# A change to a kernel

A Trainium2 kernel in raw Bass. Each change is traced through the code before it is run; then its result is given, and at the end why.

## The inputs

From the reference program:

~~~python
kernel_name = 'mk_adj_preln_d1_adj_512_a08dc8'
_drawn_inputs = setup_inputs
def setup_inputs(seed: int = 0):
    np.random.seed(seed)
    _w = jnp.asarray
    def _rec_inputs():
        import jax
        import jax.numpy as jnp
        _gk = jax.random.key(seed)
        x = -0.0002928 + 1 * jax.random.normal(jax.random.fold_in(_gk, 1), (8, 2048, 512), jnp.float32)
        _a = jax.random.bernoulli(jax.random.fold_in(_gk, 2), 0.00195312, (8, 2048, 2048))
        _a = jnp.logical_or(_a, jnp.swapaxes(_a, -1, -2))
        _a = jnp.logical_or(_a, jnp.eye(2048, dtype=bool))
        adj = _a.astype(jnp.int32)
        return x, adj
    x, adj = _rec_inputs()
    def _L0_gnn_setup():
        import jax, jax.numpy as jnp
        import numpy as np
        NEG_SLOPE = 0.2
        key = jax.random.key(seed)
        k1, k2, k3, k4, k5 = jax.random.split(key, 5)
        B, N, H = (8, 1024, 512)
        node_features = jax.random.normal(k1, (B, N, H), dtype=jnp.float32)
        adjacency_matrix = jax.random.randint(k2, (B, N, N), 0, 2, dtype=jnp.int32)
        scale = 1.0 / np.sqrt(2 * H)
        attn_w_src = jax.random.uniform(k3, (H,), jnp.float32, -scale, scale)
        attn_w_dst = jax.random.uniform(k4, (H,), jnp.float32, -scale, scale)
        attn_b = jax.random.uniform(k5, (1,), jnp.float32, -scale, scale)
        return {'node_features': node_features, 'adjacency_matrix': adjacency_matrix, 'attn_w_src': attn_w_src, 'attn_w_dst': attn_w_dst, 'attn_b': attn_b}
    _L0_gnn_all = _L0_gnn_setup()
    _L0_gnn_in = {k: v for k, v in _L0_gnn_all.items() if k in ('attn_w_src', 'attn_w_dst', 'attn_b', )}
    del _L0_gnn_all
    return {
        "x": x,
        "adj": adj,
        "L0_gnn_attn_w_src": _L0_gnn_in["attn_w_src"],
        "L0_gnn_attn_w_dst": _L0_gnn_in["attn_w_dst"],
        "L0_gnn_attn_b": _L0_gnn_in["attn_b"],
    }
def setup_inputs(seed=0):
    import zlib
    import numpy as np
    out = dict(_drawn_inputs(seed))
    spreads = {}
    factors = {}
    for name, (base, spread) in spreads.items():
        noise = np.random.default_rng([zlib.crc32(name.encode()), seed]).standard_normal(out[name].shape)
        drawn = base * np.exp(spread * noise) if base else spread * noise
        out[name] = jnp.asarray(drawn.astype(out[name].dtype))
    for name, factor in factors.items():
        out[name] = (out[name] * factor).astype(out[name].dtype)
    return out
~~~

## The kernel

This version passes the check below. Parts that the changes do not touch are left out, as marked.

~~~python
from contextlib import ExitStack
import concourse.bass as bass
from concourse import mybir
F32 = mybir.dt.float32
F16 = mybir.dt.float16
BF16 = mybir.dt.bfloat16
I32 = mybir.dt.int32
ALU = mybir.AluOpType
ACT = mybir.ActivationFunctionType
AX = mybir.AxisListType
P = 128
SLOPE = 0.2
STEEP = 1.0 - SLOPE
EPS = 1e-5
P_SCALE = 4096.0
H_SCALE = 512.0
TINY = 2.0 ** -60
ROW_SCALE = 2.0 ** -65
LOWEST = -3.0e38
class Batch:
    def __init__(self, index, units, tiles, quarters, rows, slot, first=False, last=False):
        self.index, self.units, self.tiles, self.quarters, self.rows = index, units, tiles, quarters, rows
        self.slot = slot
        self.first = first
        self.last = last
def gnn_layer(nc, x, adj, w_src, w_dst, attn_b, out):
    B, N, H = x.shape
    T = N // P
    WIDE = 4
    Q = T // WIDE
    I = WIDE * P
    STEPS = Q * T
    MAIN = 460
    REST = H - MAIN
    HC = H + 2
    AHEAD = 2
# ... lines 37 to 39 left out
    row_scratch = nc.dram_tensor("row_scratch", [B, 2 * T * P], F32, kind="Internal").ap()
    HALVES = 2
    PER_QUARTER = 6
    NORM_STEP = [T * (t // PER_QUARTER) + 1 + 2 * (t % PER_QUARTER) for t in range(T)]
    SUM_STEP = [s + 3 if s % T < T - 5 else s + 5 for s in NORM_STEP]
    ROWS_STEP = SUM_STEP[-1] + 2
    D_MIN_STEP = (Q - 1) * T
    MASK_STEP = [[q * T + 3 * k for k in range(WIDE)] for q in range(Q)]
    TOP_STEP = [[[s + 1 + h for h in range(HALVES)] for s in MASK_STEP[q]] for q in range(Q)]
    MASK_STEP[Q - 1][0] = D_MIN_STEP - 2
    GATE_STEP = [TOP_STEP[q][WIDE - 1][HALVES - 1] for q in range(Q)]
    nc.disable_value_cache = True
    with ExitStack() as ctx:
        def sb(name, shape, dt):
            return ctx.enter_context(nc.sbuf_tensor(name, shape, dt))
        def ps(name, shape, dt):
            return ctx.enter_context(nc.psum_tensor(name, shape, dt))
        def sem(name):
            return ctx.enter_context(nc.semaphore(name))
# ... lines 59 to 61 left out
        h_hi = sb("h_hi", [P, 2, T, HC], F16)
        h_lo = sb("h_lo", [P, 2, T, HC], F16)
# ... lines 64 to 66 left out
        h_full = sb("h_full", [P, 2, H], F32)
        prod = sb("prod", [P, 2, H], F32)
        prod_junk = sb("prod_junk", [P, 2, H], BF16)
        max_junk = sb("max_junk", [P, N], BF16)
# ... lines 71 to 74 left out
        d_row = sb("d_row", [P, N], F32)
        s_row = sb("s_row", [P, 2, I], F32)
        w_src_b = sb("w_src_b", [P, H], F32)
        w_dst_b = sb("w_dst_b", [P, H], F32)
        bias_b = sb("bias_b", [P, 1], F32)
        bias_steep = sb("bias_steep", [P, 1], F32)
        ident_f = sb("ident_f", [P, P], F32)
        ident_b = sb("ident_b", [P, P], BF16)
        ident_i = sb("ident_i", [P, P], I32)
        stats = sb("stats", [P, 2, 6], F32)
        mean_var = sb("mean_var", [P, 2, 2], F32)
        var_eps = sb("var_eps", [P, 1], F32)
        minus_half = sb("minus_half", [P, 1], F32)
        rstd = sb("rstd", [P, 2], F32)
        shift = sb("shift", [P, 2], F32)
        mean_rstd = sb("mean_rstd", [P, 1], F32)
        dots = sb("dots", [P, 2 * T], F32)
# ... lines 92 to 111 left out
        acc = ps("acc", [P, WIDE, 512], F32)
# ... lines 113 to 115 left out
        weights_loaded = sem("weights_loaded")
        adj_loaded = [sem(f"adj_loaded{i}") for i in range(2)]
        x_norm_loaded = [sem(f"x_norm_loaded{i}") for i in range(4)]
        x_res_loaded = [sem(f"x_res_loaded{i}") for i in range(WIDE)]
        stored = [sem(f"stored{i}") for i in range(WIDE)]
        rows_written = sem("rows_written")
        d_row_loaded = sem("d_row_loaded")
        s_row_loaded = [sem(f"s_row_loaded{i}") for i in range(2)]
        const_step = sem("const_step")
        consts_ready = sem("consts_ready")
        bias_scaled = sem("bias_scaled")
        stats_raw = sem("stats_raw")
        stats_ready = sem("stats_ready")
# ... lines 129 to 131 left out
        shift_ready = sem("shift_ready")
        h_full_ready = sem("h_full_ready")
        h_hi_ready = sem("h_hi_ready")
        h_lo_ready = sem("h_lo_ready")
        prod_ready = sem("prod_ready")
        dot_ready = sem("dot_ready")
        rows_turned = sem("rows_turned")
        rows_ready = sem("rows_ready")
        d_min_ready = sem("d_min_ready")
        lift_raw_ready = sem("lift_raw_ready")
        lift_ready = sem("lift_ready")
        s_steep_ready = sem("s_steep_ready")
        d_steep_ready = sem("d_steep_ready")
# ... lines 145 to 147 left out
        part_ready = sem("part_ready")
# ... lines 149 to 168 left out
        x_added = [sem(f"x_added{w}") for w in range(WIDE)]
        def known_below(n, limit):
            return isinstance(n, int) and n < limit
        def batch_at(n):
            return Batch(n, STEPS * n, T * n, Q * n, N * n, n % 2, n == 0, n == B - 1)
        def over_batches(eng, body):
            with eng.Fori(0, B // 2 - 1) as pair:
                held = [eng.snap(pair * (2 * c)) for c in (1, STEPS, T, Q, N)]
                b0, b1, b2 = (Batch(*(h + c * k for h, c in zip(held, (1, STEPS, T, Q, N))), k % 2)
                              for k in range(3))
                body(b0, b1)
                body(b1, b2)
            body(batch_at(B - 2), batch_at(B - 1))
            body(batch_at(B - 1), None)
        first = batch_at(0)
        block = ctx.enter_context(nc.Block())
        def norm_products(eng, nb, t):
            n = nb.tiles + t
            eng.wait_ge(h_full_ready, n + 1)
            for v, w in enumerate((w_dst_b, w_src_b)):
                if not known_below(n, 1):
                    eng.wait_ge(dot_ready, 2 * n - 1 + v)
                eng.tensor_tensor(prod[:, v, :], h_full[:, t % 2, :], w[:, :], ALU.mult).then_inc(prod_ready, 1)
        def norm_low(eng, nb, t):
            eng.wait_ge(h_hi_ready, nb.tiles + t + 1)
            eng.tensor_tensor(h_lo[:, nb.slot, t, 0:H], h_full[:, t % 2, :], h_hi[:, nb.slot, t, 0:H],
                              ALU.subtract).then_inc(h_lo_ready, 1)
        @block.sync
        def _(sp):
            def load_x_norm(b, i):
                if not (b.first and i < 4):
                    sp.wait_ge(h_full_ready, b.tiles + i - 3)
                sp.dma_start(x_norm[:, i % 4, :], x_rows[bass.ds(b.rows + P * i, P), :]) \
                    .then_inc(x_norm_loaded[i % 4], 16)
            def load_adj(b, i):
                if not (b.first and i < 2):
                    sp.wait_ge(mask_ready, b.tiles + i - 1)
                sp.dma_start(adj_int[:, i % 2, :], adj_rows[bass.ds(b.rows + P * i, P), :]) \
                    .then_inc(adj_loaded[i % 2], 16)
            def wait_result(g, w):
                if w % 2 == 0:
                    sp.wait_ge(acc_read[w], g + 2)
                else:
                    sp.wait_ge(x_added[w], g + 1)
                sp.wait_ge(rest_added, g + 2)
            def load_x_res(b, q):
                for w in range(WIDE):
                    if not (b.first and q == 0):
                        wait_result(b.quarters + q - 1, w)
                    sp.dma_start(x_res[:, w, :], x_rows[bass.ds(b.rows + I * q + P * w, P), :]) \
                        .then_inc(x_res_loaded[w], 16)
            def store(b, q):
                for w in range(WIDE):
                    wait_result(b.quarters + q, w)
                    sp.dma_start(out_rows[bass.ds(b.rows + I * q + P * w, P), :], out_sb[:, w, :]) \
                        .then_inc(stored[w], 16)
            def write_rows(nb):
                sp.wait_ge(rows_ready, nb.index + 1)
                sp.dma_start(row_scratch[bass.ds(nb.index, 1), :].rearrange("a (r p) -> (a r) p", p=P), rows_sb[:, :]) \
                    .then_inc(rows_written, 16)
            def load_d_row(nb):
                sp.wait_ge(d_top_ready, nb.quarters)
                sp.wait_ge(rows_written, 16 * (nb.index + 1))
                sp.dma_start(d_row[:, :], row_scratch[bass.ds(nb.index, 1), 0:N].partition_broadcast(P)) \
                    .then_inc(d_row_loaded, 16)
            def load_s_row(b, q):
                if not (b.first and q == 0):
                    sp.wait_ge(score_ready, b.units + T * (q - 1) + 1)
                sp.wait_ge(rows_written, 16 * (b.index + 1))
                sp.dma_start(s_row[:, q % 2, :],
                             row_scratch[bass.ds(b.index, 1), N + I * q:N + I * (q + 1)].partition_broadcast(P)) \
                    .then_inc(s_row_loaded[q % 2], 16)
            sp.dma_start(w_src_b[:, :], w_src.rearrange("(a h) -> a h", a=1).partition_broadcast(P)) \
                .then_inc(weights_loaded, 16)
            sp.dma_start(w_dst_b[:, :], w_dst.rearrange("(a h) -> a h", a=1).partition_broadcast(P)) \
                .then_inc(weights_loaded, 16)
            sp.dma_start(bias_b[:, :], attn_b.rearrange("(a h) -> a h", a=1).partition_broadcast(P)) \
                .then_inc(weights_loaded, 16)
            for t in range(T):
                load_x_norm(first, t)
                if t == 4:
                    load_adj(first, 0)
                    load_adj(first, 1)
            load_adj(first, 2)
            load_adj(first, 3)
            write_rows(first)
            load_d_row(first)
            load_s_row(first, 0)
            for i in range(T, T + 4):
                load_x_norm(first, i)
            for i in range(WIDE, WIDE + 2):
                load_adj(first, i)
            load_x_res(first, 0)
            def steps(b, after):
                for s in range(STEPS):
                    q = s // T
                    for p in range(Q):
                        for k in range(WIDE):
                            i = WIDE * (p + 1) + k + 2
                            if s == MASK_STEP[p][k] and (i < T or after):
                                load_adj(b, i)
                    if s % T == 1 and q > 0:
                        store(b, q - 1)
                        load_x_res(b, q)
                    for t in range(T):
                        if s == NORM_STEP[t] + 2 and after and (t + 4 < T or not after.last):
                            load_x_norm(after, t + 4)
                    if s == ROWS_STEP and after:
                        write_rows(after)
                        load_d_row(after)
                    if s == q * T + 10 and q < Q - 1:
                        load_s_row(b, q + 1)
                    if s == (Q - 1) * T + 10 and after:
                        load_s_row(after, 0)
                store(b, Q - 1)
                if after:
                    load_x_res(after, 0)
# ... lines 286 to 289 left out
        def _(pool):
            nc.gpsimd.memset(ident_f[:, :], 0.0).then_inc(const_step, 1)
            nc.gpsimd.memset(minus_half[:, :], -0.5).then_inc(consts_ready, 1)
            nc.gpsimd.memset(row_mul[:, :], STEEP).then_inc(const_step, 1)
            pool.wait_ge(const_step, 2)
            nc.gpsimd.memset(row_mul[0:T, :], ROW_SCALE).then_inc(consts_ready, 1)
            nc.gpsimd.affine_select(out=ident_f[:, :], in_=ident_f[:, :], compare_op=ALU.not_equal, fill=1.0,
                                    base=0, pattern=[[-1, P]], channel_multiplier=1).then_inc(const_step, 1)
            pool.wait_ge(const_step, 3)
            nc.gpsimd.tensor_copy(ident_b[:, :], ident_f[:, :]).then_inc(consts_ready, 1)
            nc.gpsimd.tensor_copy(ident_i[:, :], ident_f[:, :]).then_inc(consts_ready, 1)
            nc.gpsimd.memset(h_hi[:, :, :, H:HC], H_SCALE).then_inc(consts_ready, 1)
            pool.wait_ge(weights_loaded, 48)
            pool.nop(nofuse=True)
            nc.gpsimd.tensor_scalar(bias_steep[:, :], bias_b[:, :], STEEP, None, ALU.mult).then_inc(bias_scaled, 1)
            pool.wait_ge(bias_scaled, 1)
            nc.gpsimd.tensor_copy(row_add[:, :], bias_steep[0:2 * T, :]).then_inc(bias_scaled, 1)
            pool.wait_ge(bias_scaled, 2)
            nc.gpsimd.memset(row_add[0:T, :], 0.0).then_inc(consts_ready, 1)
            pool.wait_ge(consts_ready, 6)
            def norm_scalars(nb, t):
                n = nb.tiles + t
                pool.wait_ge(stats_ready, n + 1)
                pool.nop(nofuse=True)
                nc.gpsimd.tensor_scalar(var_eps[:, :], mean_var[:, t % 2, 1:2], EPS, H_SCALE ** -2,
                                        ALU.add, ALU.mult).then_inc(var_ready, 1)
                if not known_below(n, 2):
                    pool.wait_ge(h_full_ready, n - 1)
                pool.wait_ge(var_ready, n + 1)
                nc.gpsimd.tensor_tensor(rstd[:, t % 2:t % 2 + 1], var_eps[:, :], minus_half[:, :],
                                        ALU.pow).then_inc(rstd_ready, 1)
                pool.wait_ge(rstd_ready, n + 1)
                nc.gpsimd.tensor_tensor(mean_rstd[:, :], mean_var[:, t % 2, 0:1], rstd[:, t % 2:t % 2 + 1],
                                        ALU.mult).then_inc(mean_rstd_ready, 1)
                pool.wait_ge(mean_rstd_ready, n + 1)
                pool.nop(nofuse=True)
                nc.gpsimd.tensor_scalar(shift[:, t % 2:t % 2 + 1], mean_rstd[:, :], -1.0, None,
                                        ALU.mult).then_inc(shift_ready, 1)
            def batch_scalars(nb):
                pool.wait_ge(d_min_ready, nb.index + 1)
                pool.nop(nofuse=True)
                nc.gpsimd.tensor_scalar(lift_raw[:, :], d_min[:, :], -SLOPE / ROW_SCALE, 1.0,
                                        ALU.mult, ALU.add).then_inc(lift_raw_ready, 1)
                if not nb.first:
                    pool.wait_ge(gate_ready, nb.quarters)
                    pool.wait_ge(exp_bias_ready, nb.index)
                pool.wait_ge(lift_raw_ready, nb.index + 1)
                pool.nop(nofuse=True)
                nc.gpsimd.tensor_scalar(lift[:, :], lift_raw[:, :], 1.0, None, ALU.max).then_inc(lift_ready, 1)
                pool.wait_ge(dot_ready, 2 * nb.tiles + 2 * T)
                pool.nop(nofuse=True)
                nc.gpsimd.tensor_scalar(s_steep[:, :], dots[:, T:2 * T], STEEP, bias_steep[:, 0:1],
                                        ALU.mult, ALU.add).then_inc(s_steep_ready, 1)
            def fix_adj(nb, q, k):
                t = WIDE * q + k
                pool.wait_ge(adj_loaded[k % 2], 8 * nb.tiles + 16 * (t // 2 + 1))
                nc.gpsimd.tensor_tensor(adj_int[:, k % 2, t * P:(t + 1) * P], adj_int[:, k % 2, t * P:(t + 1) * P],
                                        ident_i[:, :], ALU.add).then_inc(adj_fixed, 1)
            def gates(nb, q):
                g = nb.quarters + q
                pool.wait_ge(d_top_ready, g + 1)
                pool.nop(nofuse=True)
                nc.gpsimd.tensor_scalar(d_max[:, :], d_top[:, :], TINY, 1.0 / ROW_SCALE,
                                        ALU.add, ALU.mult).then_inc(d_max_ready, 1)
                pool.wait_ge(d_max_ready, g + 1)
                pool.wait_ge(s_steep_ready, nb.index + 1)
                pool.nop(nofuse=True)
                nc.gpsimd.tensor_scalar(w_low[:, :], d_max[:, :], SLOPE, None, ALU.mult).then_inc(w_parts_ready, 1)
                nc.gpsimd.tensor_scalar(w_high[:, :], d_max[:, :], STEEP, None, ALU.mult).then_inc(w_parts_ready, 1)
                pool.wait_ge(w_parts_ready, 2 * (g + 1))
                nc.gpsimd.tensor_tensor(w_sum[:, :], w_high[:, :], s_steep[:, WIDE * q:WIDE * (q + 1)],
                                        ALU.add).then_inc(w_sum_ready, 1)
                pool.wait_ge(w_sum_ready, g + 1)
                pool.nop(nofuse=True)
                nc.gpsimd.tensor_scalar(w_pos[:, :], w_sum[:, :], 0.0, None, ALU.max).then_inc(w_pos_ready, 1)
                pool.wait_ge(w_pos_ready, g + 1)
                nc.gpsimd.tensor_tensor(w_max[:, :], w_low[:, :], w_pos[:, :], ALU.add).then_inc(w_max_ready, 1)
                pool.wait_ge(w_max_ready, g + 1)
                pool.wait_ge(lift_ready, nb.index + 1)
                pool.nop(nofuse=True)
                if not known_below(g, 1):
                    pool.wait_ge(gate_diag_ready, g)
                    pool.nop(nofuse=True)
                nc.gpsimd.tensor_scalar(gate[:, :], w_max[:, :], lift[:, 0:1], -1.0 / TINY,
                                        ALU.add, ALU.mult).then_inc(gate_ready, 1)
            def add_x(b, q, w):
                g = b.quarters + q
                pool.wait_ge(acc_read[w], g + 2)
                pool.wait_ge(x_res_loaded[w], 16 * g + 16)
                nc.gpsimd.tensor_tensor(out_sb[:, w, 0:MAIN], out_sb[:, w, 0:MAIN], x_res[:, w, 0:MAIN],
                                        ALU.add).then_inc(x_added[w], 1)
            for t in range(T):
                norm_scalars(first, t)
            for k in range(WIDE):
                fix_adj(first, 0, k)
            batch_scalars(first)
            gates(first, 0)
            def steps(b, after):
                for s in range(STEPS):
                    q = s // T
                    for p in range(Q):
                        nq, nb = (p + 1, b) if p < Q - 1 else (0, after)
                        if nb:
                            for k in range(WIDE):
                                if s == max(MASK_STEP[p][k] - 2, 0):
                                    fix_adj(nb, nq, k)
                            if s == GATE_STEP[p]:
                                gates(nb, nq)
                    if s % T == 0 and q > 0:
                        add_x(b, q - 1, 1)
                        add_x(b, q - 1, 3)
                    if after:
                        done = NORM_STEP.index(s - 2) if s - 2 in NORM_STEP else None
                        if done is not None:
                            norm_products(pool, after, done)
                        if s in NORM_STEP:
                            norm_scalars(after, NORM_STEP.index(s))
                        if done is not None:
                            norm_low(pool, after, done)
                        if s == D_MIN_STEP:
                            batch_scalars(after)
                add_x(b, Q - 1, 1)
                add_x(b, Q - 1, 3)
            over_batches(pool, steps)
        @block.scalar
        def _(act):
            def normalise(nb, t):
                n = nb.tiles + t
                act.wait_ge(x_norm_loaded[t % 4], 4 * nb.tiles + 16 * (t // 4 + 1))
                act.wait_ge(shift_ready, n + 1)
                if not known_below(n, 2):
                    act.wait_ge(h_lo_ready, n - 1)
                nc.scalar.activation(h_full[:, t % 2, :], x_norm[:, t % 4, :], ACT.Relu,
                                     bias=shift[:, t % 2:t % 2 + 1],
                                     scale=rstd[:, t % 2:t % 2 + 1]).then_inc(h_full_ready, 1)
                act.wait_ge(h_full_ready, n + 1)
                if not nb.first:
                    act.wait_ge(unit_done, nb.units - STEPS + 1)
                nc.scalar.activation(h_hi[:, nb.slot, t, 0:H], h_full[:, t % 2, :],
                                     ACT.Copy).then_inc(h_hi_ready, 1)
            def sum_products(nb, t):
                n = nb.tiles + t
                for v in range(2):
                    act.wait_ge(prod_ready, 2 * n + v + 1)
                    if t == 0 and v == 0 and not nb.first:
                        act.wait_ge(rows_turned, nb.index)
                        act.wait_ge(s_steep_ready, nb.index)
                        act.wait_ge(d_steep_ready, nb.index)
                        act.wait_ge(exp_bias_ready, nb.index)
                    nc.scalar.activation(prod_junk[:, v, :], prod[:, v, :], ACT.Copy, scale=1.0 / H_SCALE,
                                         accum_out=dots[:, v * T + t:v * T + t + 1]).then_inc(dot_ready, 1)
            def set_exp_bias(nb):
                if not nb.first:
                    act.wait_ge(prob_ready, nb.units)
                act.wait_ge(lift_ready, nb.index + 1)
                act.wait_ge(dot_ready, 2 * nb.tiles + 2 * T)
                nc.scalar.activation(exp_bias[:, :], dots[:, 0:T], ACT.Identity,
                                     bias=lift[:, 0:1]).then_inc(exp_bias_ready, 1)
            def probabilities(b, s):
                u = b.units + s
                j = s % T
                act.wait_ge(score_ready, u + 1)
                if s == 0:
                    act.wait_ge(exp_bias_ready, b.index + 1)
                nc.scalar.activation(prob[:, s % 2, :], score[:, s % 2, :], ACT.Exp,
                                     bias=exp_bias[:, j:j + 1]).then_inc(prob_ready, 1)
                act.wait_ge(prob_ready, u + 1)
                nc.scalar.activation(prob_hi[:, s % 4, :], prob[:, s % 2, :], ACT.Copy,
                                     scale=P_SCALE).then_inc(prob_hi_ready, 1)
            def scale_result(b, q, w):
                g = b.quarters + q
                act.wait_ge(inv_ready, g + 1)
                act.wait_ge(stored[w], 16 * g + 16)
                if w < WIDE - 1:
                    act.wait_ge(acc_ready, (WIDE - 1) * g + w + 1)
                else:
                    act.wait_ge(unit_done, b.units + T * (q + 1))
                nc.scalar.activation(out_sb[:, w, 0:MAIN], acc[:, w, 0:MAIN], ACT.Copy,
                                     scale=inv_sum[:, w:w + 1]).then_inc(acc_read[w], 1)
            for t in range(T + 1):
                if t < T:
                    normalise(first, t)
                if t > 0:
                    sum_products(first, t - 1)
            set_exp_bias(first)
            for s in range(AHEAD):
                probabilities(first, s)
            def steps(b, after):
                for s in range(STEPS):
                    a = s + AHEAD
                    if a == STEPS and after:
                        set_exp_bias(after)
                    if s % T == T - 1:
                        scale_result(b, s // T, 1)
                    if a < STEPS or after:
                        probabilities(b if a < STEPS else after, a % STEPS)
                    if after:
                        for t in range(T):
                            if s == NORM_STEP[t] + 2:
                                normalise(after, t)
                            if s == SUM_STEP[t]:
                                sum_products(after, t)
                    if s % T == T - 1:
                        scale_result(b, s // T, 3)
            over_batches(act, steps)
        @block.vector
        def _(dve):
            def norm_stats(nb, t):
                n = nb.tiles + t
                dve.wait_ge(x_norm_loaded[t % 4], 4 * nb.tiles + 16 * (t // 4 + 1))
                nc.vector.bn_stats(stats[:, t % 2, :], x_norm[:, t % 4, :]).then_inc(stats_raw, 1)
            def norm_mean_var(nb, t):
                n = nb.tiles + t
                dve.wait_ge(stats_raw, n + 1)
                if not known_below(n, 2):
                    dve.wait_ge(shift_ready, n - 1)
                dve.nop(nofuse=True)
                nc.vector.bn_aggr(mean_var[:, t % 2, :], stats[:, t % 2, :]).then_inc(stats_ready, 1)
            def take_rows(nb):
                dve.wait_ge(consts_ready, 6)
                dve.wait_ge(rows_turned, nb.index + 1)
                if not nb.first:
                    dve.wait_ge(rows_written, 16 * nb.index)
                nc.vector.tensor_scalar(rows_sb[:, :], rows_ps[0:2 * T, 0:P], row_mul[:, 0:1], row_add[:, 0:1],
                                        ALU.mult, ALU.add).then_inc(rows_ready, 1)
            def take_d_min(nb):
                dve.wait_ge(d_row_loaded, 16 * (nb.index + 1))
                if not nb.first:
                    dve.wait_ge(lift_raw_ready, nb.index)
                nc.vector.tensor_reduce(d_min[:, :], d_row[:, :], AX.X, ALU.min).then_inc(d_min_ready, 1)
            def make_mask(nb, q, k):
                g = nb.quarters + q
                dve.wait_ge(adj_fixed, nb.tiles + WIDE * q + k + 1)
                if not known_below(g, 2):
                    dve.wait_ge(mask_turned, T * (g - 1) + 1)
                nc.vector.tensor_scalar(mask[:, q % 2, k, :], adj_int[:, k % 2, :], 0.0, TINY,
                                        ALU.is_equal, ALU.max).then_inc(mask_ready, 1)
            def search_mask(nb, q, k, h):
                n = nb.tiles + WIDE * q + k
                g = nb.quarters + q
                cols = slice(h * N // HALVES, (h + 1) * N // HALVES)
                if h == 0:
                    dve.wait_ge(mask_ready, n + 1)
                    dve.wait_ge(d_row_loaded, 16 * (nb.index + 1))
                if not known_below(n, 1):
                    dve.wait_ge(part_ready, HALVES * n)
                if k == 0 and not known_below(g, 1):
                    dve.wait_ge(d_top_ready, g)
                dve.nop(nofuse=True)
                nc.vector.tensor_tensor_reduce(max_junk[:, cols], d_row[:, cols], mask[:, q % 2, k, cols], 1.0,
                                               LOWEST, ALU.subtract, ALU.max,
                                               d_part[:, h, k:k + 1]).then_inc(part_ready, 1)
            def join_parts(nb, q):
                g = nb.quarters + q
                dve.wait_ge(part_ready, HALVES * WIDE * (g + 1))
                if not known_below(g, 1):
                    dve.wait_ge(d_max_ready, g)
                nc.vector.tensor_tensor(d_top[:, :], d_part[:, 0, :], d_part[:, 1, :],
                                        ALU.max).then_inc(d_top_ready, 1)
            def set_d_steep(nb):
                if not nb.first:
                    dve.wait_ge(score_ready, nb.units)
                dve.wait_ge(dot_ready, 2 * nb.tiles + 2 * T)
                nc.vector.tensor_scalar(d_steep[:, :], dots[:, 0:T], -STEEP, None,
                                        ALU.mult).then_inc(d_steep_ready, 1)
            def scores(b, s):
                u = b.units + s
                q, j = s // T, s % T
                if s == 0:
                    dve.wait_ge(d_steep_ready, b.index + 1)
                if j == 0:
                    dve.wait_ge(s_row_loaded[q % 2], 8 * b.quarters + 16 * (q // 2 + 1))
                dve.wait_ge(mask_turned, u + 1)
                nc.vector.scalar_tensor_tensor(score[:, s % 2, :], s_row[:, q % 2, :], d_steep[:, j:j + 1],
                                               gate_ps[s % 2][:, 0:I], ALU.max, ALU.add).then_inc(score_ready, 1)
            def low_halves(b, s):
                u = b.units + s
                dve.wait_ge(prob_hi_ready, u + 1)
                nc.vector.scalar_tensor_tensor(prob_lo[:, s % 4, :], prob[:, s % 2, :], P_SCALE,
                                               prob_hi[:, s % 4, :], ALU.mult,
                                               ALU.subtract).then_inc(prob_lo_ready, 1)
            def take_rest(b, q):
                g = b.quarters + q
                dve.wait_ge(rest_ready, g + 1)
                dve.wait_ge(rest_added, g + 1)
                for w in range(1, WIDE, 2):
                    dve.wait_ge(acc_read[w], g + 1)
                columns = acc_rest[:, 0:WIDE * (REST + 1)].rearrange("p (w c) -> p w c", w=WIDE)
                nc.vector.reciprocal(inv_sum[:, :], columns[:, :, REST]).then_inc(inv_ready, 1)
                nc.vector.tensor_copy(rest_sb[:, :, :], columns[:, :, 0:REST]).then_inc(rest_read, 1)
            def finish(b, q, w):
                g = b.quarters + q
                dve.wait_ge(acc_ready, (WIDE - 1) * g + w + 1)
                dve.wait_ge(inv_ready, g + 1)
                dve.wait_ge(x_res_loaded[w], 16 * g + 16)
                dve.wait_ge(stored[w], 16 * g + 16)
                nc.vector.scalar_tensor_tensor(out_sb[:, w, 0:MAIN], acc[:, w, 0:MAIN], inv_sum[:, w:w + 1],
                                               x_res[:, w, 0:MAIN], ALU.mult, ALU.add).then_inc(acc_read[w], 1)
            def finish_rest(b, q):
                g = b.quarters + q
# ... lines 590 to 598 left out
            def diagonals(nb, q):
                g = nb.quarters + q
                dve.wait_ge(gate_ready, g + 1)
                if not known_below(g, 2):
                    dve.wait_ge(mask_turned, T * (g - 1) + 1)
                for k in range(WIDE):
                    last = nc.vector.tensor_scalar(gate_diag[:, q % 2, k, :], ident_b[:, :], gate[:, k:k + 1],
                                                   None, ALU.mult)
                last.then_inc(gate_diag_ready, 1)
            dve.sem_inc(rest_read, 1)
            dve.sem_inc(rest_added, 1)
            for w in range(WIDE):
                dve.sem_inc(acc_read[w], 1)
                dve.sem_inc(stored[w], 16)
            dve.wait_ge(weights_loaded, 48)
            for t in range(T + 2):
                if t < T:
                    norm_stats(first, t)
                    norm_mean_var(first, t)
                if t > 1:
                    norm_products(dve, first, t - 2)
                    norm_low(dve, first, t - 2)
            take_rows(first)
            set_d_steep(first)
            for k in range(WIDE):
                make_mask(first, 0, k)
            take_d_min(first)
            for k in range(WIDE):
                for h in range(HALVES):
                    search_mask(first, 0, k, h)
            join_parts(first, 0)
            diagonals(first, 0)
            scores(first, 0)
            scores(first, 1)
            low_halves(first, 0)
            def steps(b, after):
                for s in range(STEPS):
                    q = s // T
                    a = s + AHEAD
                    if a == STEPS and after:
                        set_d_steep(after)
                    if a < STEPS or after:
                        scores(b if a < STEPS else after, a % STEPS)
                    if s % T == T - 1:
                        take_rest(b, q)
                    if a - 1 < STEPS or after:
                        low_halves(b if a - 1 < STEPS else after, (a - 1) % STEPS)
                    if s % T == T - 1:
                        finish(b, q, 0)
                        finish(b, q, 2)
                    if s % T == 0 and q > 0:
                        finish_rest(b, q - 1)
                    if after:
                        for t in range(T):
                            if s == NORM_STEP[t]:
                                norm_stats(after, t)
                        if s == ROWS_STEP:
                            take_rows(after)
                        if s == D_MIN_STEP:
                            take_d_min(after)
                    for p in range(Q):
                        nq, nb = (p + 1, b) if p < Q - 1 else (0, after)
                        if nb:
                            for k in range(WIDE):
                                if s == MASK_STEP[p][k]:
                                    make_mask(nb, nq, k)
                                for h in range(HALVES):
                                    if s == TOP_STEP[p][k][h]:
                                        search_mask(nb, nq, k, h)
                            if s == GATE_STEP[p]:
                                join_parts(nb, nq)
                            if s == GATE_STEP[p] + 2:
                                diagonals(nb, nq)
                    if after:
                        for t in range(T):
                            if s == NORM_STEP[t]:
                                norm_mean_var(after, t)
                finish_rest(b, Q - 1)
            over_batches(dve, steps)
        @block.tensor
        def _(pe):
            def turn_rows(nb):
                pe.wait_ge(dot_ready, 2 * nb.tiles + 2 * T)
                if not nb.first:
                    pe.wait_ge(rows_ready, nb.index)
                nc.tensor.transpose(rows_ps[0:2 * T, 0:P], dots[:, :], ident_f[:, :]).then_inc(rows_turned, 1)
            def turn_masks(b, s):
                u = b.units + s
                q, j = s // T, s % T
                if j == 0:
                    pe.wait_ge(gate_diag_ready, b.quarters + q + 1)
                    pe.wait_ge(mask_ready, b.tiles + WIDE * (q + 1))
                for k in range(WIDE):
                    last = nc.tensor.matmul(gate_ps[s % 2][:, k * P:(k + 1) * P],
                                            mask[:, q % 2, k, j * P:(j + 1) * P], gate_diag[:, q % 2, k, :],
                                            start=True, stop=True)
                last.then_inc(mask_turned, 1)
            def multiply(b, s):
                u = b.units + s
                q, j = s // T, s % T
                if s == 0:
                    pe.wait_ge(h_lo_ready, b.tiles + T)
                hi = h_hi[:, b.slot, j, :]
                lo = h_lo[:, b.slot, j, :]
                start, stop = j == 0, j == T - 1
                if start:
                    pe.wait_ge(rest_read, b.quarters + q + 1)
                for w in range(WIDE):
                    p_hi = prob_hi[:, s % 4, w * P:(w + 1) * P]
# ... lines 708 to 718 left out
                for w in range(WIDE):
                    if start:
                        pe.wait_ge(acc_read[w], b.quarters + q + 1)
                    p_hi = prob_hi[:, s % 4, w * P:(w + 1) * P]
                    p_lo = prob_lo[:, s % 4, w * P:(w + 1) * P]
                    main = acc[:, w, 0:MAIN]
                    nc.tensor.matmul(main, p_hi, hi[:, 0:MAIN], start=start, stop=False)
                    nc.tensor.matmul(main, p_hi, lo[:, 0:MAIN], start=False, stop=False)
                    last = nc.tensor.matmul(main, p_lo, hi[:, 0:MAIN], start=False, stop=stop)
                    if stop and w < WIDE - 1:
                        last.then_inc(acc_ready, 1)
                last.then_inc(unit_done, 1)
            pe.wait_ge(consts_ready, 6)
            turn_rows(first)
            turn_masks(first, 0)
            turn_masks(first, 1)
            def steps(b, after):
                for s in range(STEPS):
                    a = s + AHEAD
                    if s == ROWS_STEP and after:
                        turn_rows(after)
                    pe.wait_ge(prob_lo_ready, b.units + s + 1)
                    if a < STEPS or after:
                        turn_masks(b if a < STEPS else after, a % STEPS)
                    multiply(b, s)
            over_batches(pe, steps)
_INS = ["x", "adj", "L0_gnn_attn_w_src", "L0_gnn_attn_w_dst", "L0_gnn_attn_b"]
def kernel(**inputs):
# ... lines 747 to 752 left out
    for name in _INS:
        a = _np.ascontiguousarray(inputs[name])
        arrays[f"in_{name}_dram"] = a
        args.append(nc.dram_tensor(f"in_{name}_dram", a.shape, _mybir.dt.from_np(a.dtype), kind="ExternalInput").ap())
    x = arrays["in_x_dram"]
    args.append(nc.dram_tensor("out_0_dram", x.shape, _mybir.dt.from_np(x.dtype), kind="ExternalOutput").ap())
# ... lines 759 to 762 left out
~~~

## The check

Each version is built for the chip and then run in the instruction-level simulator with its race detector on. The run must end, and the outputs must be finite and agree with the reference within bounds. A version can fail by a data race, a semaphore race, a deadlock, NaN or inf, wrong values, a read of memory that it has not written, or a refusal by the build. The simulator fills memory that was never written with NaN and refuses most reads of bytes that still belong to an earlier tile. The race detector takes semaphore waits and drains, with what follows from them, as order. Queue order serves between TensorE's matmuls and transposes, except in the row-tile case below; on another engine it does not order a compute instruction's write after an earlier compute instruction's read, whatever the distance. It also counts as data races, when nothing orders them, two engines on one PSUM bank and 32-partition quadrant, reads included; two matmuls from different row tiles of one tiling mode into one bank and quadrant; and two Pool instructions in which different Q7 cores both read or both write the same 16 partitions, the cores being counted from each operand's start partition. A wait on an engine's compute instruction covers its earlier compute instructions. Most reads of SBUF or PSUM bytes last written under another tensor's name are refused, padding included.

## Change 1, to the kernel above

~~~diff
--- before.py
+++ after.py
@@ -48,6 +48,8 @@
     TOP_STEP = [[[s + 1 + h for h in range(HALVES)] for s in MASK_STEP[q]] for q in range(Q)]
     MASK_STEP[Q - 1][0] = D_MIN_STEP - 2
     GATE_STEP = [TOP_STEP[q][WIDE - 1][HALVES - 1] for q in range(Q)]
+    FIRST_MASK = [8, 10, 13, 15]
+    FIRST_LOAD = [4, 6, 12, 14]
     nc.disable_value_cache = True
     with ExitStack() as ctx:
         def sb(name, shape, dt):
@@ -80,6 +82,8 @@
         bias_steep = sb("bias_steep", [P, 1], F32)
         ident_f = sb("ident_f", [P, P], F32)
         ident_b = sb("ident_b", [P, P], BF16)
+        ones_f = sb("ones_f", [P, P], F32)
+        d_diag = sb("d_diag", [P, 2, P], F32)
         ident_i = sb("ident_i", [P, P], I32)
         stats = sb("stats", [P, 2, 6], F32)
         mean_var = sb("mean_var", [P, 2, 2], F32)
@@ -119,7 +123,7 @@
         x_res_loaded = [sem(f"x_res_loaded{i}") for i in range(WIDE)]
         stored = [sem(f"stored{i}") for i in range(WIDE)]
         rows_written = sem("rows_written")
-        d_row_loaded = sem("d_row_loaded")
+        d_row_ready = sem("d_row_ready")
         s_row_loaded = [sem(f"s_row_loaded{i}") for i in range(2)]
         const_step = sem("const_step")
         consts_ready = sem("consts_ready")
@@ -135,6 +139,8 @@
         h_lo_ready = sem("h_lo_ready")
         prod_ready = sem("prod_ready")
         dot_ready = sem("dot_ready")
+        d_diag_ready = sem("d_diag_ready")
+        d_spread = sem("d_spread")
         rows_turned = sem("rows_turned")
         rows_ready = sem("rows_ready")
         d_min_ready = sem("d_min_ready")
@@ -182,17 +188,6 @@
             body(batch_at(B - 1), None)
         first = batch_at(0)
         block = ctx.enter_context(nc.Block())
-        def norm_products(eng, nb, t):
-            n = nb.tiles + t
-            eng.wait_ge(h_full_ready, n + 1)
-            for v, w in enumerate((w_dst_b, w_src_b)):
-                if not known_below(n, 1):
-                    eng.wait_ge(dot_ready, 2 * n - 1 + v)
-                eng.tensor_tensor(prod[:, v, :], h_full[:, t % 2, :], w[:, :], ALU.mult).then_inc(prod_ready, 1)
-        def norm_low(eng, nb, t):
-            eng.wait_ge(h_hi_ready, nb.tiles + t + 1)
-            eng.tensor_tensor(h_lo[:, nb.slot, t, 0:H], h_full[:, t % 2, :], h_hi[:, nb.slot, t, 0:H],
-                              ALU.subtract).then_inc(h_lo_ready, 1)
         @block.sync
         def _(sp):
             def load_x_norm(b, i):
@@ -230,7 +225,7 @@
                 sp.wait_ge(d_top_ready, nb.quarters)
                 sp.wait_ge(rows_written, 16 * (nb.index + 1))
                 sp.dma_start(d_row[:, :], row_scratch[bass.ds(nb.index, 1), 0:N].partition_broadcast(P)) \
-                    .then_inc(d_row_loaded, 16)
+                    .then_inc(d_row_ready, 16)
             def load_s_row(b, q):
                 if not (b.first and q == 0):
                     sp.wait_ge(score_ready, b.units + T * (q - 1) + 1)
@@ -246,13 +241,10 @@
                 .then_inc(weights_loaded, 16)
             for t in range(T):
                 load_x_norm(first, t)
-                if t == 4:
-                    load_adj(first, 0)
-                    load_adj(first, 1)
-            load_adj(first, 2)
-            load_adj(first, 3)
+                for k in range(WIDE):
+                    if t == FIRST_LOAD[k]:
+                        load_adj(first, k)
             write_rows(first)
-            load_d_row(first)
             load_s_row(first, 0)
             for i in range(T, T + 4):
                 load_x_norm(first, i)
@@ -299,6 +291,7 @@
             nc.gpsimd.tensor_copy(ident_b[:, :], ident_f[:, :]).then_inc(consts_ready, 1)
             nc.gpsimd.tensor_copy(ident_i[:, :], ident_f[:, :]).then_inc(consts_ready, 1)
             nc.gpsimd.memset(h_hi[:, :, :, H:HC], H_SCALE).then_inc(consts_ready, 1)
+            nc.gpsimd.memset(ones_f[:, :], 1.0).then_inc(consts_ready, 1)
             pool.wait_ge(weights_loaded, 48)
             pool.nop(nofuse=True)
             nc.gpsimd.tensor_scalar(bias_steep[:, :], bias_b[:, :], STEEP, None, ALU.mult).then_inc(bias_scaled, 1)
@@ -306,7 +299,7 @@
             nc.gpsimd.tensor_copy(row_add[:, :], bias_steep[0:2 * T, :]).then_inc(bias_scaled, 1)
             pool.wait_ge(bias_scaled, 2)
             nc.gpsimd.memset(row_add[0:T, :], 0.0).then_inc(consts_ready, 1)
-            pool.wait_ge(consts_ready, 6)
+            pool.wait_ge(consts_ready, 7)
             def norm_scalars(nb, t):
                 n = nb.tiles + t
                 pool.wait_ge(stats_ready, n + 1)
@@ -325,6 +318,17 @@
                 pool.nop(nofuse=True)
                 nc.gpsimd.tensor_scalar(shift[:, t % 2:t % 2 + 1], mean_rstd[:, :], -1.0, None,
                                         ALU.mult).then_inc(shift_ready, 1)
+            def norm_products(nb, t):
+                n = nb.tiles + t
+                pool.wait_ge(h_full_ready, n + 1)
+                for v, w in enumerate((w_dst_b, w_src_b)):
+                    pool.wait_ge(dot_ready, 2 * n - 1 + v)
+                    nc.gpsimd.tensor_tensor(prod[:, v, :], h_full[:, t % 2, :], w[:, :],
+                                            ALU.mult).then_inc(prod_ready, 1)
+            def norm_low(nb, t):
+                pool.wait_ge(h_hi_ready, nb.tiles + t + 1)
+                nc.gpsimd.tensor_tensor(h_lo[:, nb.slot, t, 0:H], h_full[:, t % 2, :], h_hi[:, nb.slot, t, 0:H],
+                                        ALU.subtract).then_inc(h_lo_ready, 1)
             def batch_scalars(nb):
                 pool.wait_ge(d_min_ready, nb.index + 1)
                 pool.nop(nofuse=True)
@@ -378,10 +382,14 @@
                 pool.wait_ge(x_res_loaded[w], 16 * g + 16)
                 nc.gpsimd.tensor_tensor(out_sb[:, w, 0:MAIN], out_sb[:, w, 0:MAIN], x_res[:, w, 0:MAIN],
                                         ALU.add).then_inc(x_added[w], 1)
-            for t in range(T):
-                norm_scalars(first, t)
-            for k in range(WIDE):
-                fix_adj(first, 0, k)
+            for t in range(T + 1):
+                if t < T:
+                    norm_scalars(first, t)
+                if t > 0:
+                    norm_low(first, t - 1)
+                for k in range(WIDE):
+                    if t == FIRST_MASK[k] - 1:
+                        fix_adj(first, 0, k)
             batch_scalars(first)
             gates(first, 0)
             def steps(b, after):
@@ -401,11 +409,11 @@
                     if after:
                         done = NORM_STEP.index(s - 2) if s - 2 in NORM_STEP else None
                         if done is not None:
-                            norm_products(pool, after, done)
+                            norm_products(after, done)
                         if s in NORM_STEP:
                             norm_scalars(after, NORM_STEP.index(s))
                         if done is not None:
-                            norm_low(pool, after, done)
+                            norm_low(after, done)
                         if s == D_MIN_STEP:
                             batch_scalars(after)
                 add_x(b, Q - 1, 1)
@@ -419,6 +427,8 @@
                 act.wait_ge(shift_ready, n + 1)
                 if not known_below(n, 2):
                     act.wait_ge(h_lo_ready, n - 1)
+                    if nb.first:
+                        act.wait_ge(dot_ready, 2 * (n - 1))
                 nc.scalar.activation(h_full[:, t % 2, :], x_norm[:, t % 4, :], ACT.Relu,
                                      bias=shift[:, t % 2:t % 2 + 1],
                                      scale=rstd[:, t % 2:t % 2 + 1]).then_inc(h_full_ready, 1)
@@ -466,11 +476,24 @@
                     act.wait_ge(unit_done, b.units + T * (q + 1))
                 nc.scalar.activation(out_sb[:, w, 0:MAIN], acc[:, w, 0:MAIN], ACT.Copy,
                                      scale=inv_sum[:, w:w + 1]).then_inc(acc_read[w], 1)
-            for t in range(T + 1):
+            def spread_diagonal(t):
+                act.wait_ge(dot_ready, 2 * t + 1)
+                if t > 1:
+                    act.wait_ge(d_spread, t - 1)
+                nc.scalar.activation(d_diag[:, t % 2, :], ident_f[:, :], ACT.Copy,
+                                     scale=dots[:, t:t + 1]).then_inc(d_diag_ready, 1)
+            def take_d_row(w):
+                act.wait_ge(d_spread, WIDE * (w + 1))
+                nc.scalar.activation(d_row[:, I * w:I * (w + 1)], acc[:, w, 0:I], ACT.Copy,
+                                     scale=ROW_SCALE).then_inc(d_row_ready, 16 // WIDE)
+            act.wait_ge(consts_ready, 7)
+            for t in range(T + 3):
                 if t < T:
                     normalise(first, t)
-                if t > 0:
-                    sum_products(first, t - 1)
+                if t > 2:
+                    spread_diagonal(t - 3)
+                    if (t - 3) % WIDE == WIDE - 1:
+                        take_d_row((t - 3) // WIDE)
             set_exp_bias(first)
             for s in range(AHEAD):
                 probabilities(first, s)
@@ -505,15 +528,24 @@
                     dve.wait_ge(shift_ready, n - 1)
                 dve.nop(nofuse=True)
                 nc.vector.bn_aggr(mean_var[:, t % 2, :], stats[:, t % 2, :]).then_inc(stats_ready, 1)
+            def first_dots(t):
+                dve.wait_ge(h_full_ready, t + 1)
+                for v, w in enumerate((w_dst_b, w_src_b)):
+                    if t > 0:
+                        dve.wait_ge(dot_ready, 2 * t - 1 + v)
+                    dve.nop(nofuse=True)
+                    nc.vector.tensor_tensor_reduce(max_junk[:, v * H:(v + 1) * H], h_full[:, t % 2, :], w[:, :],
+                                                   1.0 / H_SCALE, 0.0, ALU.mult, ALU.add,
+                                                   dots[:, v * T + t:v * T + t + 1]).then_inc(dot_ready, 1)
             def take_rows(nb):
-                dve.wait_ge(consts_ready, 6)
+                dve.wait_ge(consts_ready, 7)
                 dve.wait_ge(rows_turned, nb.index + 1)
                 if not nb.first:
                     dve.wait_ge(rows_written, 16 * nb.index)
                 nc.vector.tensor_scalar(rows_sb[:, :], rows_ps[0:2 * T, 0:P], row_mul[:, 0:1], row_add[:, 0:1],
                                         ALU.mult, ALU.add).then_inc(rows_ready, 1)
             def take_d_min(nb):
-                dve.wait_ge(d_row_loaded, 16 * (nb.index + 1))
+                dve.wait_ge(d_row_ready, 16 * (nb.index + 1))
                 if not nb.first:
                     dve.wait_ge(lift_raw_ready, nb.index)
                 nc.vector.tensor_reduce(d_min[:, :], d_row[:, :], AX.X, ALU.min).then_inc(d_min_ready, 1)
@@ -530,8 +562,15 @@
                 cols = slice(h * N // HALVES, (h + 1) * N // HALVES)
                 if h == 0:
                     dve.wait_ge(mask_ready, n + 1)
-                    dve.wait_ge(d_row_loaded, 16 * (nb.index + 1))
-                if not known_below(n, 1):
+                if known_below(n, WIDE):
+                    dve.wait_ge(d_row_ready, 16 * (h + 1) // HALVES)
+                elif h == 0:
+                    dve.wait_ge(d_row_ready, 16 * (nb.index + 1))
+                if known_below(n, WIDE):
+                    dve.wait_ge(dot_ready, 2 * T)
+                    if k + h:
+                        dve.wait_ge(part_ready, WIDE * h + k)
+                else:
                     dve.wait_ge(part_ready, HALVES * n)
                 if k == 0 and not known_below(g, 1):
                     dve.wait_ge(d_top_ready, g)
@@ -610,22 +649,24 @@
             for w in range(WIDE):
                 dve.sem_inc(acc_read[w], 1)
                 dve.sem_inc(stored[w], 16)
-            dve.wait_ge(weights_loaded, 48)
             for t in range(T + 2):
                 if t < T:
                     norm_stats(first, t)
                     norm_mean_var(first, t)
+                if t == 0:
+                    dve.wait_ge(weights_loaded, 48)
                 if t > 1:
-                    norm_products(dve, first, t - 2)
-                    norm_low(dve, first, t - 2)
+                    first_dots(t - 2)
+                for k in range(WIDE):
+                    if t == FIRST_MASK[k]:
+                        make_mask(first, 0, k)
             take_rows(first)
             set_d_steep(first)
             for k in range(WIDE):
-                make_mask(first, 0, k)
+                search_mask(first, 0, k, 0)
             take_d_min(first)
             for k in range(WIDE):
-                for h in range(HALVES):
-                    search_mask(first, 0, k, h)
+                search_mask(first, 0, k, 1)
             join_parts(first, 0)
             diagonals(first, 0)
             scores(first, 0)
@@ -728,7 +769,11 @@
                     if stop and w < WIDE - 1:
                         last.then_inc(acc_ready, 1)
                 last.then_inc(unit_done, 1)
-            pe.wait_ge(consts_ready, 6)
+            pe.wait_ge(consts_ready, 7)
+            for t in range(T):
+                pe.wait_ge(d_diag_ready, t + 1)
+                nc.tensor.matmul(acc[:, t // WIDE, P * (t % WIDE):P * (t % WIDE + 1)], ones_f[:, :],
+                                 d_diag[:, t % 2, :], start=True, stop=True).then_inc(d_spread, 1)
             turn_rows(first)
             turn_masks(first, 0)
             turn_masks(first, 1)
~~~

### Trace

1. The diff, in order.
 - FIRST_MASK and FIRST_LOAD: step lists for the opening batch.
 - New SBUF `ones_f` (512 B per partition) and `d_diag` (1 KiB).
 - `d_row_loaded` becomes `d_row_ready`; new semaphores `d_diag_ready`, `d_spread`.
 - Shared `norm_products` and `norm_low` go, and return as Pool-only functions.
 - Sync: adj loads are interleaved; `load_d_row(first)` is dropped.
 - Pool: memset of `ones_f`, `consts_ready` threshold 7; the opening loop gains `norm_low` and spread-out `fix_adj`.
 - ACT: `normalise` gains a `dot_ready` wait; the opening loop loses `sum_products`, gains `spread_diagonal` and `take_d_row`.
 - DVE: `first_dots` replaces `norm_products`; new `d_row_ready` thresholds, search order and mask placement.
 - PE: 16 matmuls into `acc` before `turn_rows(first)`.

2. Constants. The `consts_ready` increments are minus_half, row_mul, ident_b, ident_i, h_hi columns, ones_f, row_add: 7. The last is also the last of them issued on Pool, and ident_f precedes it. Waits for 7 cover `ones_f` and `ident_f` before PE and ACT read them. SBUF grows by 1.5 KiB per partition; several allocations are left out, so no total can be formed.

3. Does the opening adj schedule lock up? T = 16. Sync issues `load_adj(first, 2)` after x load 12 and waits `mask_ready` 1. Mask 0 is made at DVE t=8, which needs x tiles up to 8 and `fix_adj` 0 at Pool t=7, after `norm_low(6)`. Tiles through 12 are already loading, so the wait is met. Load 3 at t=14 waits for mask 1, made at DVE t=10. Mask 2 at DVE t=13 needs Pool t=12, which waits stats 13 (DVE t=12) and h_hi 12. That is `normalise(11)`, needing `dot_ready` 20, from `first_dots(9)` at DVE t=11. Mask 3 at t=15 needs `normalise(13)`, hence 24 dots, given at t=13. No cycle here.

4. Is `h_full` overwritten early? `normalise(2)` waits `h_lo_ready` 1 and `dot_ready` 2, so the readers of tile 0 are done. At n=16, belonging to the next batch, the dots wait is absent, but `set_exp_bias(first)` made ACT wait `dot_ready` 32 earlier. Ordered.

5. `spread_diagonal(t)` waits `dot_ready` 2t+1, the v=0 dot of tile t; DVE alone increments up to 32. Slot t%2 is reused after `d_spread` t-1, meaning tile t-2's matmul is complete. A Copy with a [P,1] scale is a form already used by `scale_result`. For t=15, the wait is 31; fine.

6. PSUM. Could ACT read an `acc` bank that PE is writing? Tiles 0..3 go to bank w=0; `take_d_row(0)` waits `d_spread` 4, and tile 4 goes to bank 1. For w=3 the wait is 16. Each `start=True` matmul clears has_written bits over its bank, not data, as the Trainium skill's PSUM page states, so the four column blocks survive together. The later `multiply(b, 0)` follows `prob_lo_ready` 1, which depends on ACT's probabilities, issued after all four `take_d_row`; the banks are free by then.

7. Values of `d_row`: ones.T @ diag gives dots[j] on every partition, times ROW_SCALE, equal to what `rows_sb` row t holds through row_mul with row_add 0. `d_row_ready` climbs 4, 8, 12, 16. Half 0 (columns 0..1023) waits 8, banks 0 and 1; half 1 waits 16. The batch-1 DMA adds its 16 only after `d_top_ready` 4, so it cannot meet these waits.

8. Search order: `part_ready` waits are h*4+k, 0..7, each the preceding increment. `max_junk` is shared with `first_dots`, and the wait `dot_ready` 32 orders that. Later n=4 waits 8. Closed.

9. Removed block. The opening `norm_products` also did `.then_inc(prod_ready, 1)` twice per tile, 32 increments for the first batch. Does anything replace them? `first_dots` increments only `dot_ready`. `dve.sem_inc` lines seed `rest_read`, `rest_added`, `acc_read`, `stored`; not `prod_ready`. So after the prologue `prod_ready` is 0, while `dot_ready` is 32 and `h_lo_ready` 16.

10. Consumer: `act.wait_ge(prod_ready, 2 * n + v + 1)` with `n = nb.tiles + t`, not changed by the diff; the hunks around `sum_products` keep a constant offset of 10 lines. For batch 1, tiles = 16, so t=0, v=0 waits for 33.

11. Producer in the first trip of `over_batches`, after = batch 1. NORM_STEP[0] = 1, so Pool at s=3 calls `norm_products(after, 0)`, n=16: it waits `dot_ready` 31 and then 32, both met, and `prod_ready` becomes 2. At s=5, n=17 waits `dot_ready` 33 for v=0. That 33rd increment must come from `sum_products(after, 0)` on ACT, at SUM_STEP[0] = 4, which is waiting for `prod_ready` 33. Pool stands at `dot_ready` 32, ACT at `prod_ready` 2.

12. Can another instruction release either? After the prologue, `dot_ready` is incremented only by ACT's `sum_products`, and `prod_ready` only by Pool's `norm_products`. The omitted lines inside the engines' functions are in `finish_rest`, in `multiply` and at the end of Sync's; the others held setup. All stood in a version whose counts came to exactly 32 per batch, so an extra seed of 32 there would have released every wait early. ACT and Pool wait for each other; ACT then gives no further probabilities, DVE and PE dry up, and Sync stalls.

13. Weighing: the prologue's new accesses are ordered, including the riskiest, ACT reading `acc` behind `d_spread`. The failure met on every schedule is the missing 32 counts of `prod_ready`, reached at step 4 of batch 0. The forecast is a hang before any result of batch 1.

Verdict before the run: it deadlocks (chance of passing: 3 in 100).

### Result

The version deadlocked.

~~~text
DeadlockException: Deadlock detected!
simulate(): machine quiescent with 41 timeline(s) still parked — deadlock:
  core 0 I-11657: parked on SemWait { wait: SyncWait { sync_type: semaphore, id: 157, ant_name: Some("prob_hi_ready"), wait_mode: sem_ge_reg, wait_value: None, wait_reg: Some("DVE_tmp_11654") }, receive_overhead_ns: 7 }
  core 0 I-18139: parked on SemWait { wait: SyncWait { sync_type: semaphore, id: 158, ant_name: Some("prob_lo_ready"), wait_mode: sem_ge_reg, wait_value: None, wait_reg: Some("PE_tmp_18136") }, receive_overhead_ns: 29 }
~~~

## Trying a fix

Steps 9 to 12 found this fault. The printed message, which shows two of 41 parked timelines, has DVE at `prob_hi_ready` and PE at `prob_lo_ready`: both starve behind ACT, held at `prod_ready` 33. The repair rebases that wait, since batch 0 no longer raises `prod_ready`.

~~~diff
--- before.py
+++ after.py
@@ -441,5 +441,5 @@
                 n = nb.tiles + t
                 for v in range(2):
-                    act.wait_ge(prod_ready, 2 * n + v + 1)
+                    act.wait_ge(prod_ready, 2 * (n - T) + v + 1)
                     if t == 0 and v == 0 and not nb.first:
                         act.wait_ge(rows_turned, nb.index)
~~~

Batch 1 now waits for 1 and 2, exactly Pool's first two products, and every later batch keeps 32 per batch. `sum_products` is no longer called for batch 0, so no threshold is negative. `dot_ready` still gets 32 per batch, so Pool's waits stay right. The remaining risk is a fault past the old stop, in the reuse of `dots`, `d_row` or `acc`; the waits on `exp_bias_ready`, `d_top_ready` and `prob_lo_ready` appear to order those. Chance of passing: 88 in 100.

The patched version passed the check.

The pass confirms that 33 was the wrong threshold and that no second fault hid behind it in the simulator; the patched version was not run on a chip. It cures the fault: each `sum_products` read still follows the Pool product that it needs, and no overlap or part of the change is given up. The printed code shows no other wait on `prod_ready` to mend.

## Why change 1 failed

The deciding rule comes from the code: a semaphore wait must be reachable by the increments left. Before the change, the opening `norm_products(dve, first, t - 2)` calls gave two increments for each of 16 tiles, so `2 * n + v + 1` was right for every batch. A chip would hang too, since the Trainium skill's page on debugging hangs lists unsatisfiable semaphore waits as a cause (not run).

The trace in hindsight. The forecast was right. Steps 9 to 11 decided it. Step 11 misplaces Pool's stop, though: `norm_products` for n = 17 waits for `h_full_ready` 18 before any `dot_ready`, and ACT's `normalise` for that tile comes at s = 5, after the blocked wait of s = 4. Pool parks there and never reaches the wait for `dot_ready` 33; ACT and Pool still wait for each other. Step 8 is false in one count: "h*4+k, 0..7". The guard `if k + h:` skips the first search, so seven waits remain, 1 to 7. Step 12 partly rests on left-out lines, reasoning that no unseen seed of 32 exists; the deadlock settles that doubt. The SBUF total, left open in step 2, is settled for the check by the build having run. The pass of the patched version settles the opening accesses in the simulator.

To carry over. When a change replaces a prologue's producers with others, list every semaphore the removed instructions incremented, and recompute each later absolute wait that counted those increments.
